# A change to a kernel

A Trainium2 kernel in raw Bass. Each change is traced through the code before it is run; then its result is given, and at the end why.

## The inputs

From the reference program:

~~~python
kernel_name = 'mk_decoder_preln_d4_seqx_r4_38baa7'
~~~

The reference program's inputs, by name, type and shape:

~~~text
x: float32 [16, 128, 256]
ctx_768: float32 [16, 128, 192]
L0_attn_Wq: float32 [256, 256]
L0_attn_bq: float32 [256]
L0_attn_Wk: float32 [256, 256]
L0_attn_bk: float32 [256]
L0_attn_Wv: float32 [256, 256]
L0_attn_bv: float32 [256]
L0_attn_Wo: float32 [256, 256]
L0_attn_bo: float32 [256]
L0_xattn_Wq: float32 [256, 256]
L0_xattn_bq: float32 [256]
L0_xattn_Wk: float32 [192, 256]
L0_xattn_bk: float32 [256]
L0_xattn_Wv: float32 [192, 256]
L0_xattn_bv: float32 [256]
L0_xattn_Wo: float32 [256, 256]
L0_xattn_bo: float32 [256]
L0_xattn_ln_gamma: float32 [256]
L0_xattn_ln_beta: float32 [256]
L0_ffn_Wr: float32 [256, 32]
L0_ffn_br: float32 [32]
L0_ffn_Wg_s: float32 [256, 128]
L0_ffn_bg_s: float32 [128]
L0_ffn_Wu_s: float32 [256, 128]
L0_ffn_bu_s: float32 [128]
L0_ffn_Wd_s: float32 [128, 256]
L0_ffn_bd_s: float32 [256]
L0_ffn_Wg: float32 [32, 256, 128]
L0_ffn_bg: float32 [32, 128]
L0_ffn_Wu: float32 [32, 256, 128]
L0_ffn_bu: float32 [32, 128]
L0_ffn_Wd: float32 [32, 128, 256]
L0_ffn_bd: float32 [32, 256]
L1_attn_W_q: float32 [256, 256]
L1_attn_W_k: float32 [256, 256]
L1_attn_W_v: float32 [256, 256]
L1_attn_W_o: float32 [256, 256]
L1_attn_centers: float32 [16, 64, 16]
L1_attn_log_scales: float32 [16, 64]
L1_attn_amplitudes: float32 [16, 64]
L1_xattn_Wq: float32 [256, 1024]
L1_xattn_Wk: float32 [192, 1024]
L1_xattn_Wv: float32 [192, 1024]
L1_xattn_Wo: float32 [1024, 256]
L1_xattn_bo: float32 [256]
L1_ffn_w_gate: float32 [1024, 256]
L1_ffn_w_up: float32 [1024, 256]
L1_ffn_w_down: float32 [256, 1024]
L2_attn_norm_w: float32 [256]
L2_attn_out_w_blk: float32 [256, 512]
L2_attn_out_b_blk: float32 [256]
L2_attn_f_in_w: float32 [1288, 256]
L2_attn_f_conv_w: float32 [768, 4]
L2_attn_f_conv_b: float32 [768]
L2_attn_f_dt_bias: float32 [8]
L2_attn_f_A_log: float32 [8]
L2_attn_f_D: float32 [8]
L2_attn_f_gnorm_w: float32 [512]
L2_attn_f_out_w: float32 [256, 512]
L2_attn_b_in_w: float32 [1288, 256]
L2_attn_b_conv_w: float32 [768, 4]
L2_attn_b_conv_b: float32 [768]
L2_attn_b_dt_bias: float32 [8]
L2_attn_b_A_log: float32 [8]
L2_attn_b_D: float32 [8]
L2_attn_b_gnorm_w: float32 [512]
L2_attn_b_out_w: float32 [256, 512]
L2_xattn_Wq: float32 [256, 512]
L2_xattn_Wk: float32 [192, 512]
L2_xattn_Wv: float32 [192, 512]
L2_xattn_Wout: float32 [512, 256]
L2_xattn_bout: float32 [256]
L2_ffn_Wg: float32 [256, 8]
L2_ffn_W1: float32 [8, 256, 512]
L2_ffn_W2: float32 [8, 512, 256]
L3_attn_proj_w: float32 [256, 256]
L3_attn_proj_b: float32 [256]
L3_attn_wq: float32 [16, 16, 16]
L3_attn_wk: float32 [16, 16, 16]
L3_xattn_Wq: float32 [256, 512]
L3_xattn_Wk: float32 [192, 512]
L3_xattn_Wv: float32 [192, 512]
L3_xattn_Wo: float32 [512, 256]
L3_xattn_bo: float32 [256]
L3_ffn_W_fc: float32 [1024, 256]
L3_ffn_b_fc: float32 [1024]
L3_ffn_A_fc: float32 [16, 256]
L3_ffn_B_fc: float32 [1024, 16]
L3_ffn_W_proj: float32 [256, 1024]
L3_ffn_b_proj: float32 [256]
L3_ffn_A_proj: float32 [16, 1024]
L3_ffn_B_proj: float32 [256, 16]
~~~

## The kernel

This version passes the check below. Parts that the changes do not touch are left out, as marked.

~~~python
from contextlib import ExitStack, contextmanager
import itertools
from itertools import count
import numpy as np
import concourse.bass as bass
from concourse import mybir
F32 = mybir.dt.float32
BF16 = mybir.dt.bfloat16
I32 = mybir.dt.int32
ALU = mybir.AluOpType
ACT = mybir.ActivationFunctionType
AX = mybir.AxisListType
# ... lines 13 to 16 left out
GROUP = 4
GROUPS = BATCH // GROUP
GT = GROUP * SEQ
TOKENS = BATCH * SEQ
# ... lines 21 to 31 left out
        self.side, self.coming, self.issued, self.mine = "left", [], [0, 0], 1
@contextmanager
def phase(k, title, signals):
# ... lines 35 to 38 left out
    with ExitStack() as stack:
        sems = {}
        for number, name in zip(mine, signals.split()):
            sems[name] = stack.enter_context(nc.semaphore(f"{title}{k.count}_{name}", num=number))
# ... lines 43 to 92 left out
        self.engine, self.sem, self.count = engine, sem, 0
# ... lines 94 to 132 left out
    for _, _, _, engine, _ in jobs:
# ... lines 134 to 137 left out
        rows, columns = jobs[n][:2]
# ... lines 139 to 196 left out
def feature_jobs(dst, weights, source, rows, width, bias=None, n0=0):
# ... lines 198 to 203 left out
def token_pairs(k, source, rows, j, weights, columns, bias=None):
# ... lines 205 to 208 left out
def residual_jobs(k, g, source, tiles, weights, bias=None):
    jobs = []
    for j in range(GROUP):
        x = k.x[:, bass.ds(g * GROUP + j, 1), :]
# ... lines 213 to 218 left out
        last = nc.vector.bn_stats(k.stats[:, j, :], source(j))
    link(last)
    for j in range(GROUP):
        last = nc.vector.bn_aggr(k.moments[:, j, :], k.stats[:, j, :])
# ... lines 223 to 228 left out
def norm_part(k, g, dst, banks=(0, 1), all_tokens=None):
    nc = k.nc
    part = Part("norm", "step measured rooted normed turned")
    def source(j):
        return k.x[:, bass.ds(g * GROUP + j, 1), :].rearrange("p o d -> p (o d)")
    @part.vector
    def _(dve, s):
# ... lines 236 to 244 left out
        if all_tokens is not None:
            nc.vector.tensor_copy(all_tokens[:, 1, bass.ds(g * GT, GT)], k.ps[:, banks[1], :])
# ... lines 247 to 256 left out
    def _(act, s):
# ... lines 258 to 261 left out
        if all_tokens is not None:
            nc.scalar.activation(all_tokens[:, 0, bass.ds(g * GT, GT)], k.ps[:, banks[0], :], ACT.Copy)
# ... lines 264 to 271 left out
def sb(k, stack, name, shape, dtype=F32):
    k.names += 1
    return stack.enter_context(k.nc.sbuf_tensor(f"{name}_{k.names}", shape, dtype, side=k.side))
# ... lines 275 to 293 left out
def l0_attn(k):
# ... lines 295 to 297 left out
    with ExitStack() as stack:
# ... lines 299 to 305 left out
        side = sb(k, stack, "side", [P, 2])
# ... lines 307 to 358 left out
        with phase(k, "attention", names) as (block, s_):
# ... lines 360 to 524 left out
            def _(act):
# ... lines 526 to 539 left out
                def take_job(job):
# ... lines 541 to 546 left out
                    elif kind == "k":
# ... lines 548 to 558 left out
                for s in slots:
# ... lines 560 to 574 left out
                    elif step is not None and step >= 2:
# ... lines 576 to 594 left out
def cross_attention(k, layer, heads, wo_name, bo_name, kept=None):
# ... lines 596 to 601 left out
    with ExitStack() as stack:
# ... lines 603 to 655 left out
        with phase(k, "cross", names) as (block, s_):
# ... lines 657 to 668 left out
            def _(pe):
                done = {"double": 0, "project": 0, "xturn": 0}
                def double_took(job):
# ... lines 672 to 675 left out
                    elif half:
# ... lines 677 to 854 left out
            def _(act):
# ... lines 856 to 897 left out
                for s in slots:
# ... lines 899 to 914 left out
                    elif step in (2, 3):
# ... lines 916 to 937 left out
class Kept:
    JOBS = [(kind, g, i) for g in range(GROUPS) for kind in ("keys", "values") for i in range(2)]
    PIECES = 3 * len(JOBS)
    def __init__(self, k, stack, layer, ring):
# ... lines 942 to 945 left out
        self.made, self.took = (stack.enter_context(nc.semaphore(f"{layer}_{m}")) for m in ("made", "took"))
        self.stored = [stack.enter_context(nc.semaphore(f"{layer}_stored{r}")) for r in range(ring)]
# ... lines 948 to 994 left out
def l0_xattn(k):
# ... lines 996 to 998 left out
    LENGTHS, OUTER, INNER = slice(0, 2 * GROUP), slice(2 * GROUP, 3 * GROUP), slice(3 * GROUP, 4 * GROUP)
    with ExitStack() as stack:
# ... lines 1001 to 1006 left out
        side = sb(k, stack, "side", [P, 2])
# ... lines 1008 to 1037 left out
        def jobs_of(s):
            g, jj = group_of(s), step_of(s)
            first, second, late = (), (), []
            if in_group(g):
                if jj < 2:
                    first, second = ("qk", g, 2 * jj), ("qk", g, 2 * jj + 1)
                elif jj == 2:
# ... lines 1045 to 1072 left out
        with phase(k, "attention", names) as (block, s_):
# ... lines 1074 to 1082 left out
            def _(pe):
# ... lines 1084 to 1100 left out
                def make(job):
# ... lines 1102 to 1111 left out
                    elif kind == "qk":
# ... lines 1113 to 1119 left out
                    elif kind == "v":
# ... lines 1121 to 1295 left out
            def _(act):
# ... lines 1297 to 1310 left out
                def take_job(job):
# ... lines 1312 to 1317 left out
                    elif kind == "k":
# ... lines 1319 to 1383 left out
def l0_ffn(k):
    nc = k.nc
    E, TOP, INNER = 32, 8, 128
    COLS = 2 * KD * INNER + DIM
    n = "L0_ffn_"
    SIZES = (4, 8, 4)
    FIRST = (0, 4, 12)
    CHUNKS = ((0,), (1, 2), (3,))
    TILES = [t * TOP + E - 1 for t in SIZES]
    BEGIN = [sum(TILES[:g]) for g in range(3)]
# ... lines 1394 to 1399 left out
    with ExitStack() as stack:
# ... lines 1401 to 1404 left out
        before = sb(k, stack, "before", [P, P])
# ... lines 1406 to 1413 left out
        rows = sb(k, stack, "rows", [P, BATCH, DIM])
# ... lines 1415 to 1420 left out
        top, total = sb(k, stack, "top", [P, 8, TOP]), sb(k, stack, "total", [P, 8])
        which, which_now = sb(k, stack, "which", [P, 8, TOP], mybir.dt.uint32), sb(k, stack, "which_now", [P, 8 * TOP])
        mine, slots = sb(k, stack, "mine", [P, E * 8]), sb(k, stack, "slots", [P, E * 8])
        is_it = sb(k, stack, "is_it", [P, GROUP * TOP, E])
        full, spare = sb(k, stack, "full", [P, E], I32), sb(k, stack, "spare", [P, E])
        ends, bases = sb(k, stack, "ends", [P, 3, E]), sb(k, stack, "bases", [P, 3, E])
        place = sb(k, stack, "place", [P, GROUP * TOP])
        index = sb(k, stack, "index", [P, FIRST[2], TOP], mybir.dt.uint32)
        share = sb(k, stack, "share", [P, FIRST[2], TOP])
        behind = sb(k, stack, "behind", [3 * E, max(TILES)])
        one_hot = sb(k, stack, "one_hot", [3 * E, ALL], BF16)
        owner = sb(k, stack, "owner", [1, ALL], I32)
        bias_parts = sb(k, stack, "bias_parts", [3 * E, DIM], BF16)
        tile_in = sb(k, stack, "tile_in", [P, 4, DIM])
        tileT = sb(k, stack, "tileT", [P, 2, DIM])
        gate, hidden, hiddenT = (sb(k, stack, m, [P, 2, INNER]) for m in ("gate", "hidden", "hiddenT"))
        tile_out = k.normed
        def index_of(tiles):
            if tiles.start >= FIRST[2]:
                return k.last_index[:, tiles.start - FIRST[2]:tiles.stop - FIRST[2], :]
            return index[:, tiles, :]
        def share_of(g):
            return k.last_share[:, :, :] if g == 2 else share[:, FIRST[g]:FIRST[g] + SIZES[g], :]
        def gate_bank(u):
            return k.ps[:, 2 + u % 2, 0:DIM]
        def hidden_bank(u):
            return k.ps[:, 4, sl(u % 2)]
        def out_bank(u):
            return k.ps[:, 5 + u % 2, 0:DIM]
        def turned_bank(m):
            return k.ps[:, m % 2, 0:DIM]
        JOBS = (("x", 0, 0), ("x", 0, 1), ("route", 0), ("rank", 0), ("shift", 0), ("own", 0), ("choose", 0),
                ("x", 1, 0), ("x", 1, 1), ("x", 2, 0), ("x", 2, 1), ("route", 1),
                ("rank", 1), ("shift", 1), ("own", 1), ("choose", 1), ("choose", 2), ("x", 3, 0), ("x", 3, 1), ("route", 2),
                ("rank", 2), ("shift", 2), ("own", 2), ("choose", 3))
        LATE = JOBS[-7:]
        LATE_AT = dict(zip(LATE, (1, 2, 4, 16, 24, 32, 38)))
        LATE_PIECES = (6, 8, 10, 12, 14, 18, 20, 22, 24, 28, 34)
        BANK = {"route": 7, "rank": 7, "shift": 0, "own": 0}
        LATE_BANK = 7
        TAKER = {"x": "act", "route": "act", "choose": "act", "rank": "dve", "shift": "dve", "own": "dve"}
        def bank_of(job):
            if job in LATE:
                return LATE_BANK
            if job[0] in BANK:
                return BANK[job[0]]
            return job[2] if job[0] == "x" else job[1] % 2
        def taken(job):
            return TAKER[job[0]], sum(TAKER[j[0]] == TAKER[job[0]] for j in JOBS[:JOBS.index(job) + 1])
        def job_before(job):
            same = [j for j in JOBS[:JOBS.index(job)] if bank_of(j) == bank_of(job)]
            return same[-1] if same else None
        def is_tile(u):
            return 0 <= u < ALL
        def group_of(m):
            return sum(m >= at for at in BEGIN) - 1
        def scatter_at(g, j):
            return (0, max(0, j - 6), BEGIN[1] + 2 + j)[g]
        def gather_at(g, j):
            return (BEGIN[1] + 36 + j, BEGIN[2] + 6 + j * 3 // 4)[g]
        COMBINED = {}
        for g in range(2):
            for t in range(FIRST[g], FIRST[g] + SIZES[g]):
                at = gather_at(g, TOP * (t - FIRST[g]) + TOP - 1) + 4
                if at + 2 < ALL:
                    for c in range(TOP):
                        COMBINED.setdefault(at + c // 3, []).append((t, c))
        LEFT = sorted(set(range(FIRST[2])) - {t for pieces in COMBINED.values() for t, _ in pieces})
        names = ("weighted split measured rooted normed step act_took dve_took made marked weighed padded indexed upped silued "
                 "multiplied hidden_turned hidden_copied downed out_taken tile_turned tile_copied combined read0 read1 read2 read3")
# ... lines 1491 to 1496 stand in the diff
            def job_made(engine, job):
                engine.wait_ge(s["made"], JOBS.index(job) + 1)
            @block.sync
            def _(sp):
                fetch_next(k, sp)
                sp.dma_start(experts[:, E, :], k.w[n + "experts"][:, E, :]).then_inc(s["weighted"], 16)
                for part in range(4):
                    at = slice(8 * part, 8 * part + 8)
                    sp.dma_start(experts[:, at, :], k.w[n + "experts"][:, at, :]).then_inc(s["weighted"], 16)
# ... lines 1506 to 1512 stand in the diff
                        sp.dma_start(tile_in[:, m % 4, :], rows_dram[g][sl(m - BEGIN[g]), :]).then_inc(s[f"read{m % 4}"], 16)
                    if m >= 7:
                        j = m - 7
                        g = group_of(j)
                        sp.wait_ge(s["out_taken"], j + 1)
                        sp.dma_start(back_dram[g][sl(j - BEGIN[g]), :], tile_out[:, j % 4, :]).then_inc(s[f"wrote{j % 4}"], 16)
                for r in range(4):
                    sp.wait_ge(s[f"wrote{r}"], 16 * len(range(r, ALL, 4)))
            @block.gpsimd
            def _(pool):
                pool.wait_ge(k.zeroed, 16 * len(rows_dram))
                for g in range(3):
                    for chunk in CHUNKS[g]:
# ... lines 1526 to 1536 stand in the diff
                        pool.wait_ge(s[f"wrote{r}"], 16 * len(range(r, BEGIN[g] + TILES[g], 4)))
                    for t in range(FIRST[g], FIRST[g] + SIZES[g]):
                        if t >= 2:
                            pool.wait_ge(s["combined"], t - 1)
                        for c in range(TOP):
                            pool.wait_ge(s["out_taken"], gather_at(g, TOP * (t - FIRST[g]) + c))
                            nc.gpsimd.indirect_dma_start(rows[:, TOP * (t % 2) + c, :], None, back_dram[g][:, :],
                                                         bass.IndirectOffsetOnAxis(index[:, t, c:c + 1], 0)).then_inc(k.gathered[t % 2], 16)
            @block.tensor
            def _(pe):
                expert_of = {}
                def make(job):
                    kind, i = job[0], job[1]
                    bank = k.ps[:, bank_of(job), :]
                    if job_before(job):
                        job_taken(pe, job_before(job))
                    if kind == "x":
                        kt = job[2]
                        pe.wait_ge(s["normed"], GROUP * i + GROUP)
                        for j in range(GROUP):
                            last = nc.tensor.transpose(bank[:, sl(j)], rows[:, GROUP * i + j, sl(kt)], k.ident[:, :])
                    elif kind == "route":
                        if i == 0:
                            landed(k, pe)
                        for j in range(SIZES[i]):
                            chunk = CHUNKS[i][j // GROUP]
                            if j % GROUP == 0:
                                job_taken(pe, ("x", chunk, 1))
                            out = bank[:, sl(j, E)]
                            nc.tensor.matmul(out, k.ones[0:1, :], br[0:1, :], start=True, stop=False)
                            for kt in range(KD):
                                last = nc.tensor.matmul(out, xT[chunk][:, kt, sl(j % GROUP)], wr[:, kt, :], start=False, stop=kt == KD - 1)
                    elif kind == "rank":
                        width = E * SIZES[i]
                        pe.wait_ge(s["marked"], i + 1)
                        nc.tensor.matmul(bank[:, 0:width], before[:, :], mine[:, 0:width], start=True, stop=True)
                        last = nc.tensor.matmul(bank[:, 256:256 + width], k.ones[:, :], mine[:, 0:width], start=True, stop=True)
                    elif kind == "shift":
                        job_taken(pe, ("rank", i))
                        nc.tensor.transpose(bank[0:3 * E, 0:P], ends[:, :, :].rearrange("p a e -> p (a e)"), k.ident[:, :])
                        last = nc.tensor.transpose(bank[0:3 * E, P:2 * P], bases[:, :, :].rearrange("p a e -> p (a e)"), k.ident[:, :])
                    elif kind == "own":
                        last = nc.tensor.matmul(bank[0:1, 256:256 + TILES[i]], k.ones[0:E, 0:1], behind[0:E, 0:TILES[i]], start=True, stop=True)
                    else:
                        pe.wait_ge(s["weighed"], (0, 1, 1, 2)[i] + 1)
                        for j in range(GROUP):
                            last = nc.tensor.transpose(bank[0:E + 1, sl(j)], chosen[:, GROUP * (i == 2) + j, :], k.ident[:, :])
                    last.then_inc(s["made"], 1)
                def weight(u, at, width):
                    if not is_tile(u):
                        return experts[:, E, at:at + width]
                    return experts[:, bass.ds(expert_of[u], 1), at:at + width].rearrange("p o d -> p (o d)")
                def turn(m):
                    if m == 0:
                        for job in (("choose", 2), ("own", 1)):
                            job_taken(pe, job)
                    if m % BATCHED == 0:
                        count = min(BATCHED, ALL - m)
                        if m <= BEGIN[2] < m + count:
                            job_taken(pe, ("own", 2))
                        _, values = nc.values_load_multi_w_load_instructions(
                            owner[0:1, m:m + count], engines=[mybir.EngineType.PE], min_val=0, max_val=E - 1,
                            skip_runtime_bounds_check_because="the owners are clamped to the last expert")
                        expert_of.update({m + j: value for j, value in enumerate(values)})
                    pe.wait_ge(s[f"read{m % 4}"], 16 * (m // 4 + 1))
                    if m >= 2:
                        pe.wait_ge(s["tile_copied"], m - 1)
                    for kt in range(KD):
                        last = nc.tensor.transpose(turned_bank(m)[:, sl(kt)], tile_in[:, m % 4, sl(kt)], k.ident[:, :])
                    last.then_inc(s["tile_turned"], 1)
                def up(u):
                    if u >= 2:
                        pe.wait_ge(s["multiplied"], u - 1)
                    t = u - ALL
# ... lines 1611 to 1626 left out
                def down(u):
                    if u >= 2:
                        pe.wait_ge(s["out_taken"], u - 1)
# ... lines 1630 to 1649 left out
            def _(act):
# ... lines 1651 to 1654 left out
                def take_job(job):
# ... lines 1656 to 1660 left out
                    elif kind == "route":
                        if i >= 1:
                            act.wait_ge(s["weighed"], i)
                        out = affinity[:, 0:SIZES[i], :].rearrange("p t e -> p (t e)")
                        source, function = bank[:, 0:E * SIZES[i]], ACT.Sigmoid
# ... lines 1666 to 1695 left out
            def _(dve):
# ... lines 1697 to 1727 left out
                def mark(g):
                    T = SIZES[g]
# ... lines 1730 to 1742 left out
                    v.tensor_copy(which_now[:, 0:T * TOP], which[:, 0:T, :].rearrange("p t c -> p (t c)"))
# ... lines 1744 to 1747 left out
                    v.tensor_tensor(share_of(g), top[:, 0:T, :], total[:, 0:T].unsqueeze(2).broadcast_to([P, T, TOP]), ALU.mult)
# ... lines 1749 to 1752 left out
                def find(g, half):
                    now = which_now[:, sl(half, GROUP * TOP)].unsqueeze(2).broadcast_to([P, GROUP * TOP, E])
                    link(v.tensor_tensor(is_it[:, :, :], now, numbers[:, :].unsqueeze(1).broadcast_to([P, GROUP * TOP, E]), ALU.is_equal))
                def rank(g):
                    T = SIZES[g]
# ... lines 1758 to 1778 left out
                    for half, chunk in enumerate(CHUNKS[g]):
                        if half:
                            find(g, half)
                        mine_now = mine_slots.rearrange("p (e t) -> p t e", e=E)[:, sl(half, GROUP), :].unsqueeze(2).broadcast_to([P, GROUP, TOP, E])
# ... lines 1783 to 1788 left out
                def own(g):
# ... lines 1790 to 1793 left out
                    v.scalar_tensor_tensor(one_hot[:, BEGIN[g]:BEGIN[g] + count], tile_number[:, 0:count], bank[0:3 * E, P:P + 1],
# ... lines 1795 to 1797 left out
                    v.tensor_scalar(owner[0:1, BEGIN[g]:BEGIN[g] + count], bank[0:1, 256:256 + count], float(E - 1), None, ALU.min).then_inc(s["dve_took"], 1)
                def take(u):
                    dve.wait_ge(s["downed"], u + 1)
                    if is_tile(u):
                        if u >= 4:
                            dve.wait_ge(s[f"wrote{u % 4}"], 16 * (u // 4))
                        v.tensor_copy(tile_out[:, u % 4, :], out_bank(u)).then_inc(s["out_taken"], 1)
                    else:
                        t = u - ALL
                        v.tensor_tensor(k.x[:, t, :], out_bank(u), k.x[:, t, :], ALU.add).then_inc(s["out_taken"], 1)
# ... lines 1808 to 1817 left out
                def combine(t, c):
                    if c == 0:
                        dve.wait_ge(k.gathered[t % 2], 16 * TOP * (t // 2 + 1))
                    last = v.scalar_tensor_tensor(k.x[:, t, :], rows[:, TOP * (t % 2) + c, :], share[:, t, c:c + 1], k.x[:, t, :], ALU.mult, ALU.add)
                    if c == TOP - 1:
# ... lines 1823 to 1848 left out
                for t in LEFT:
                    for c in range(TOP):
                        combine(t, c)
def l2_ffn(k):
    nc = k.nc
    n = "L2_ffn_"
    E, INNER, TOP = 8, 512, TOKENS // 8
    M = INNER // P
    COLS = KD * INNER + M * DIM
    TILES = BATCH + E - 1
# ... lines 1859 to 1862 left out
    with ExitStack() as stack:
# ... lines 1864 to 1866 left out
        same, earlier, before, inner, order = (sb(k, stack, m, [P, P]) for m in ("same", "earlier", "before", "inner", "order"))
# ... lines 1868 to 1872 left out
        rows = sb(k, stack, "rows", [P, BATCH, DIM])
# ... lines 1874 to 1922 left out
        with phase(k, "route", names) as (block, s), ExitStack() as more:
            for m in names2.split():
                s[m] = more.enter_context(nc.semaphore(f"experts_{m}"))
            @block.sync
            def _(sp):
# ... lines 1928 to 1930 left out
                for i in range(TILES + 4):
                    if i < TILES:
                        if i == 0:
                            sp.wait_ge(k.scattered[3], 16 * BATCH)
# ... lines 1935 to 1943 left out
            def _(pool):
                pool.wait_ge(s["normed"], BATCH)
                pool.wait_ge(s["indexed"], 1)
                for t in range(BATCH):
                    nc.gpsimd.indirect_dma_start(rows_dram[:, :], bass.IndirectOffsetOnAxis(index[:, t:t + 1], 0), rows[:, t, :], None).then_inc(k.scattered[3], 16)
                pool.wait_ge(k.scattered[3], 16 * BATCH)
            @block.tensor
            def _(pe):
# ... lines 1952 to 2003 left out
                def weight(i, at, width):
                    return experts[:, bass.ds(expert_of[i], 1), at:at + width].rearrange("p o d -> p (o d)")
# ... lines 2006 to 2061 left out
            def _(dve):
# ... lines 2063 to 2075 left out
                link(v.memset(counts[:, :], float(TOP)))
# ... lines 2077 to 2086 left out
                for i in range(STEPS):
# ... lines 2088 to 2092 left out
                    link(v.scalar_tensor_tensor(passed[:, :], count_bank, float(TOP), candidate[:, :].bitcast(F32), ALU.is_ge, ALU.mult))
# ... lines 2094 to 2098 left out
                link(v.tensor_scalar(need[:, :], above_bank, -1.0, float(TOP), ALU.mult, ALU.add))
# ... lines 2100 to 2152 left out
def l3_ffn(k):
    nc = k.nc
    INNER, RANK = 1024, 16
# ... lines 2156 to 2353 left out
def l1_attn(k):
# ... lines 2355 to 2360 left out
    with ExitStack() as stack:
# ... lines 2362 to 2376 left out
        TOP, LAST = 8, BATCH - GROUP
        expert_rows = sb(k, stack, "expert_rows", [P, 2, TOP, DIM])
# ... lines 2379 to 2412 left out
        with phase(k, "affinity", names) as (block, s):
# ... lines 2414 to 2428 left out
            def _(pe):
# ... lines 2430 to 2461 left out
                def make(job):
# ... lines 2463 to 2471 left out
                    elif kind in "qk":
# ... lines 2473 to 2477 left out
                    elif kind == "v":
# ... lines 2479 to 2482 left out
                    elif kind == "pool":
# ... lines 2484 to 2489 left out
                    elif kind == "project":
# ... lines 2491 to 2516 left out
            def _(act):
# ... lines 2518 to 2540 left out
                for g in SLOTS:
                    for work in slot_work(g):
                        if work[0] == "round":
                            raise_round(work)
                        elif "act" in takers(work):
# ... lines 2546 to 2552 left out
            def _(dve):
# ... lines 2554 to 2569 left out
                            v.tensor_tensor(key_centers[rows, t, :], centers[rows, t, :], key_scales[rows, R * t + r, :], ALU.mult)
                            last = v.tensor_tensor(key_where[rows, t, :], where[rows, t, :], key_scales[rows, R * t + r, :], ALU.mult)
                    dve.wait_ge(s["summed"], 1)
                    v.tensor_tensor(shift[:, :].rearrange("p (t r) -> p r t", t=T), lengths, scales[:, :].rearrange("p (t r) -> p r t", t=T), ALU.mult)
                    link(last)
                    for t in range(T):
                        half = slice(R * t, R * t + R)
                        last = v.tensor_tensor(key_scales[:, half, :], key_lengths[:, :, t, :], key_scales[:, half, :], ALU.mult)
                    link(last)
                    link(v.tensor_copy(shift_parts[:, :, :], key_scales[:, :, :]))
                    link(v.tensor_tensor(rest[:, :, :], key_scales[:, :, :], shift_parts[:, :, :], ALU.subtract))
                    link(v.tensor_copy(shift_parts[64:P, :, :], rest[64:P, :, :]))
                    link(v.tensor_tensor(key_scales[96:P, :, :], rest[96:P, :, :], shift_parts[96:P, :, :], ALU.subtract))
                    v.tensor_copy(shift_parts[96:P, :, :], key_scales[96:P, :, :]).then_inc(s["prepared"], 1)
                def cap(work):
                    _, kind, g, t = work
                    at = ROUNDS.index(work)
                    for half in range(2):
                        dve.wait_ge(s["exped"], R * at + 2 * half + 2)
                        tile = (near_k if kind == "k" else near_q)[:, R * t + 2 * half:R * t + 2 * half + 2, :]
                        v.tensor_scalar(tile, tile, 1.0, None, ALU.min).then_inc(s["capped"], 2)
                def row(g, j):
                    return k.x[:, GROUP * g + j, :]
                def measure(g):
                    for j in range(GROUP):
                        last = v.bn_stats(k.stats[:, j, :], row(g, j))
                    link(last)
                    for j in range(GROUP):
                        last = v.bn_aggr(k.moments[:, j, :], k.stats[:, j, :])
                    link(last)
                    if g:
                        dve.wait_ge(s["rooted"], g)
                    link(v.tensor_scalar(k.rstd[:, :], k.moments[:, :, 1], LN_EPS, None, ALU.add))
                    v.reciprocal(k.rstd[:, :], k.rstd[:, :]).then_inc(s["measured"], 1)
                def norm(g):
                    dve.wait_ge(s["rooted"], g + 1)
                    if g:
                        job_made(dve, ("x", g - 1, KD - 1))
                    for j in range(GROUP):
                        last = v.tensor_scalar(k.normed[:, j, :], row(g, j), k.moments[:, j, 0:1], k.rstd[:, j:j + 1], ALU.subtract, ALU.mult)
                    last.then_inc(s["normed"], 1)
                def take(job):
                    kind, g, i = job
                    job_made(dve, job)
                    source = bank(job)
                    if kind == "v":
                        last = v.tensor_copy(values[g % 2][:, i, :, 0:D], source[:, 0:DIM].rearrange("p (h d) -> p h d", d=D))
                    elif kind == "project":
                        last = v.tensor_tensor(row(g, i), source[:, 0:DIM], row(g, i), ALU.add)
                    elif kind == "pool":
                        for side in range(2):
                            rows = sl(side, C)
                            found = source[rows, 0:2 * VW * PAIRS].rearrange("p (a d) -> p a d", d=2 * VW)
                            by = amplitude[rows, :].unsqueeze(2).broadcast_to([C, PAIRS, D])
                            v.tensor_tensor(pooled[rows, i, :, sl(side, D)], found[:, :, VW * side:VW * side + D], by, ALU.mult)
                            last = v.tensor_tensor(sums[rows, i, :, sl(side, D)],
                                                   found[:, :, VW * side + D:VW * side + VW].broadcast_to([C, PAIRS, D]), by, ALU.mult)
                    elif kind == "sum":
                        last = v.tensor_scalar(share[:, i, :], source, 1e-6, None, ALU.add)
                    else:
                        link(v.reciprocal(share[:, i, :], share[:, i, :]))
                        last = v.tensor_tensor(oT[:, i, :], source, share[:, i, :], ALU.mult)
                    last.then_inc(s["dve_took"], 1)
                    if kind == "sum":
                        job_taken(dve, job)
# ... lines 2635 to 2641 stand in the diff
                    else:
                        link(last)
                for g in SLOTS:
                    later = g + 2 if 0 <= g + 2 < GROUPS else None
                    steps = [] if later is None else [norm, measure]
                    for work in slot_work(g):
                        if len(steps) == 2 and work[0] in ("pool", "v", "x"):
                            steps.pop()(later)
                        if len(steps) == 1 and work[0] in ("v", "x"):
                            steps.pop()(later)
                        if work[0] == "round":
                            cap(work)
                            at = ROUNDS.index(work)
                            if at < 2 * GROUP:
                                for c in range(TOP // 2):
                                    combine(at // 2, at % 2 * (TOP // 2) + c)
                            if at == 2 * GROUP - 1:
                                dve.wait_ge(s["combined"], GROUP)
                        elif work[0] == "x" and work == ("x", 0, 0):
                            prepare()
                        elif "dve" in takers(work):
                            if work == ("v", 0, 0):
                                dve.wait_ge(s["cleared"], 4)
                            take(work)
            @block.gpsimd
            def _(pool):
                for t in range(2):
                    nc.gpsimd.memset(values[t][:, :, :, :], 1.0).then_inc(s["cleared"], 1)
                nc.gpsimd.memset(pooled[:, :, :, :], 0.0).then_inc(s["cleared"], 1)
                nc.gpsimd.memset(sums[:, :, :, :], 0.0).then_inc(s["cleared"], 1)
                for job in COPIES:
                    kind, g, i = job
                    job_taken(pool, job)
                    rows, found = (qT, q2) if kind == "q" else (kT, k2)
                    nc.gpsimd.tensor_tensor(found[g % 2][:, i, :], rows[g % 2][:, i, :], rows[g % 2][:, i, :], ALU.mult).then_inc(s["squared"], 1)
                    for last in {3: (0, 1), 6: (2,), 7: (3,)}.get(COPIES.index(job), ()):
# ... lines 2678 to 2685 stand in the diff
    M = INNER // P
    CHUNK = 512
    HALVES = INNER // CHUNK
    UNITS = GROUP * HALVES
    DEEP = 3
    n = "L1_ffn_"
    with ExitStack() as stack:
        wg, a = weights(k, stack, n + "w_gate", KD, INNER)
        yield a
        wu, b = weights(k, stack, n + "w_up", KD, INNER)
        wd, c = weights(k, stack, n + "w_down", M, DIM)
        ternary = [sb(k, stack, f"ternary{i}", [P, 2 * INNER], BF16) for i in range(3)]
        size = sb(k, stack, "size", [P, 3, 3])
        identb = sb(k, stack, "identb", [P, P], BF16)
        rows = [sb(k, stack, "rows", [P, GROUP, INNER]) for _ in range(2)]
        junk = rows[1][:, 0:2, :].rearrange("p a b -> p (a b)")
        gate = sb(k, stack, "gate", [P, DEEP, CHUNK])
        rounded_x = sb(k, stack, "rounded_x", [P, GROUP, DIM], BF16)
        xTb = [sb(k, stack, "xTb", [P, KD, GT], BF16) for _ in range(2)]
        rounded = [sb(k, stack, "rounded", [P, GROUP, INNER], BF16) for _ in range(2)]
        hiddenT = sb(k, stack, "hiddenT", [P, M, GT], BF16)
        peak, inverse = sb(k, stack, "peak", [P, GROUP]), sb(k, stack, "inverse", [P, GROUP])
        factor = [sb(k, stack, "factor", [P, 2, GROUP]) for _ in range(2)]
        down_factor = [sb(k, stack, "down_factor", [P, GROUP]) for _ in range(2)]
        flat = [w[:, :, :].rearrange("p a b -> p (a b)") for w in (wg, wu, wd)]
        kept = k.kept["L2_xattn"]
        kept_tables = kept.tables_in(wg)
        staging = wu[:, :, :].rearrange("p r (n c) -> p r n c", n=2)
        def kept_in(slot):
            return range(4 * slot, 4 * slot + 4) if slot < GROUPS else ()
        def kept_banks(job):
            if job % 2 == 0:
                return [k.ps[:, n, :] for n in (6, 7)]
            u = UNITS * (job // 4) + UNITS - DEEP
            return [gate_bank(u), up_bank(u)]
        def jobs_of(slot):
            if slot < 0:
                return [("x", 0)]
            jobs = [("x", slot + 1)] if slot + 1 < GROUPS else []
            if slot == 0:
                jobs.append(("spread",))
            if slot >= 1:
                jobs += [("hidden", slot - 1, i) for i in range(M // 2)] + [("down", slot - 1, i) for i in range(GROUP // 2)]
            return jobs
        JOBS = [job for slot in range(-1, GROUPS + 1) for job in jobs_of(slot)]
        TAKER = {"x": "act", "hidden": "act", "spread": "dve", "down": "dve"}
        def bank(job):
            return k.ps[:, 6 + JOBS.index(job) % 2, :]
        def gate_bank(u):
            return k.ps[:, u % DEEP, :]
        def up_bank(u):
            return k.ps[:, DEEP + u % DEEP, :]
        names = ("late_up late_down late_context step summed summed_up summed_down spread ternary measured rooted rounded_x made act_took dve_took "
                 "gated upped silued multiplied scaled rounded rounded_last")
        with phase(k, "ternary", names) as (block, s):
            def job_made(engine, job):
                engine.wait_ge(s["made"], JOBS.index(job) + 1)
            def job_taken(engine, job):
                by = TAKER[job[0]]
                engine.wait_ge(s[f"{by}_took"], sum(TAKER[j[0]] == by for j in JOBS[:JOBS.index(job) + 1]))
            @block.sync
            def _(sp):
                for name, pairs in (("late_up", b), ("late_down", c)):
                    for dst, src in pairs:
                        sp.dma_start(dst, src).then_inc(s[name], 16)
# ... lines 2751 to 2758 left out
            def _(pe):
# ... lines 2760 to 2771 left out
                def make(job):
# ... lines 2773 to 2785 left out
                    elif job[0] == "spread":
                        pe.wait_ge(s["summed_down"], 1)
                        last = nc.tensor.matmul(out[:, 0:1], k.ones[:, :], size[:, 2, 0:1], start=True, stop=True)
                    elif job[0] == "hidden":
# ... lines 2790 to 2987 left out
def l2_attn(k):
    nc = k.nc
    INNER, STATE, HEADS, WIDTH, TAPS = 512, 128, 8, 64, 4
# ... lines 2991 to 2996 left out
    with ExitStack() as stack:
# ... lines 2998 to 3096 left out
        with phase(k, "scan", names) as (block, s):
# ... lines 3098 to 3102 left out
            def _(pe):
# ... lines 3104 to 3148 left out
                def pair_bank(u, i):
                    use = 9 * u + i
                    if use >= 2:
# ... lines 3152 to 3154 left out
                        elif at <= GROUP:
# ... lines 3156 to 3203 left out
                def leave(u, j):
                    if j >= 2:
                        need(pe, "added", GROUP * u + j - 1)
                    elif is_unit(u + 1):
# ... lines 3208 to 3465 left out
def l3_attn(k):
# ... lines 3467 to 3477 left out
    with ExitStack() as stack:
# ... lines 3479 to 3489 left out
        with ExitStack() as inner:
# ... lines 3491 to 3497 left out
            with phase(k, "split", names) as (block, s):
# ... lines 3499 to 3557 left out
                def _(dve):
# ... lines 3559 to 3589 left out
                    def combine(g):
                        dve.wait_ge(k.gathered[2 + g], 16 * GROUP)
# ... lines 3592 to 3650 left out
                def _(pool):
                    for r in range(4):
                        pool.wait_ge(k.wrote[r], 16 * len(range(r, k.tiles_back, 4)))
                    for t in range(BATCH):
                        nc.gpsimd.indirect_dma_start(expert_rows[:, t, :], None, k.expert_back[:, :],
                                                     bass.IndirectOffsetOnAxis(k.place_back[:, t:t + 1], 0)).then_inc(k.gathered[2 + t // GROUP], 16)
# ... lines 3657 to 3914 left out
        rows = sl(h % 8, 16)
# ... lines 3916 to 3923 left out
        w[n + m] = i[n + m].T
    n = "L2_attn_"
    w[n + "norm_w"], w[n + "out_b"] = columns(i[n + "norm_w"]), np.repeat(row(i[n + "out_b_blk"]), P, axis=0)
    one = np.zeros((2, 3, 8, 2, 8), np.float32)
    for number in range(2):
        one[number, :, :, number, :] = np.eye(8)
    w[n + "select"] = np.repeat(one.reshape(48, 16, 1), P, axis=2)
    for name, source in (("A", "A_log"), ("dt_bias", "dt_bias")):
        w[n + name] = np.repeat(np.concatenate([row(i[f"{n}{d}_{source}"]) for d in "fb"], axis=1), P, axis=0)
    for number, d in enumerate("fb"):
        m = n + d + "_"
        w[m + "in_w"], w[m + "out_w"] = i[m + "in_w"].T, i[m + "out_w"]
        w[m + "block_w"] = i[n + "out_w_blk"][:, sl(number, DIM)].T
        w[m + "gnorm_w"], w[m + "conv_b"] = columns(i[m + "gnorm_w"]), columns(i[m + "conv_b"])
        w[m + "conv_w"] = i[m + "conv_w"].reshape(6, P, 4).transpose(1, 0, 2)
        w[m + "D"] = columns(np.repeat(i[m + "D"], 64))
        w[m + "mask"] = np.tri(P, dtype=np.float32).T if d == "f" else np.tri(P, dtype=np.float32)
    n = "L3_attn_"
    w[n + "proj_w"] = i[n + "proj_w"].T
    w[n + "proj_b"], w[n + "proj_b_all"] = columns(i[n + "proj_b"]), np.repeat(row(i[n + "proj_b"]), P, axis=0)
    for m in ("wq", "wk"):
        blocks = np.zeros((2, P, P), np.float32)
        for h in range(16):
            blocks[h // 8, sl(h % 8, 16), sl(h % 8, 16)] = i[n + m][h]
        w[n + m] = blocks.reshape(2 * P, P)
def layers(k):
    stages = [l0_attn(k), l0_xattn(k), l0_ffn(k), l1_attn(k), cross_attention(k, "L1_xattn", 16, "L1_xattn_Wo", "L1_xattn_bo"),
              l1_ffn(k), l2_attn(k), cross_attention(k, "L2_xattn", 8, "L2_xattn_Wout", "L2_xattn_bout", k.kept["L2_xattn"]), l2_ffn(k), l3_attn(k),
              cross_attention(k, "L3_xattn", 8, "L3_xattn_Wo", "L3_xattn_bo", k.kept["L3_xattn"]), l3_ffn(k)]
    k.coming = next(stages[0])
    first_loads(k)
    for i, stage in enumerate(stages):
        k.mine = i % 2
        k.due = k.issued[k.mine]
        if i + 1 < len(stages):
            k.side = ("right", "left")[i % 2]
            k.coming = next(stages[i + 1])
        k.side = ("left", "right")[i % 2]
        next(stage, None)
def first_loads(k):
    w = k.w
    x = w["x"].rearrange("b t d -> t b d")
    with phase(k, "load", "loaded") as (block, s):
        @block.sync
        def _(sp):
            first = [(k.x[:, 0:GROUP, :], x[:, 0:GROUP, :]), (k.ident[:, :], w["ident"]), (k.ones[:, :], w["ones"])]
            for dst, src in first:
                sp.dma_start(dst, src).then_inc(s["loaded"], 16)
            rest = [(k.x[:, sl(g, GROUP), :], x[:, sl(g, GROUP), :]) for g in range(1, GROUPS)]
            rest += [(k.ctxT[:, 0, :], w["ctxT"][0:P, :]), *((k.ctxT[sl(n, CTX - P), 1, :], w["ctxT"][P:CTX, :]) for n in range(2))]
            k.coming = k.coming + rest
            fetch_next(k, sp)
            sp.wait_ge(s["loaded"], 16 * len(first))
def build(nc, w, out):
    with ExitStack() as stack:
        k = Core(nc, w)
        free = sorted(nc.free_semaphores)[-2 * SIGNALS:]
        k.banks = (free[:SIGNALS], free[SIGNALS:])
        k.ps = stack.enter_context(nc.psum_tensor("ps", [P, 8, 512], F32))
        k.x = sb(k, stack, "x", [P, BATCH, DIM])
        k.ctxT = sb(k, stack, "ctxT", [P, 2, TOKENS])
        k.zeros = sb(k, stack, "zeros", [P, DIM])
        k.routed = [nc.dram_tensor(f"routed_rows{g}", (t * P, DIM), F32, kind="Internal").ap() for g, t in enumerate((63, 95, 63))]
        k.zeroed = stack.enter_context(nc.semaphore("zeroed"))
        k.scattered = [stack.enter_context(nc.semaphore(f"scattered{g}")) for g in range(4)]
# ... lines 3989 to 3994 stand in the diff
        k.ident = sb(k, stack, "ident", [P, P])
        k.ones = sb(k, stack, "ones", [P, P])
        k.stats = sb(k, stack, "stats", [P, GROUP, 6])
        k.moments = sb(k, stack, "moments", [P, GROUP, 2])
        k.rstd = sb(k, stack, "rstd", [P, GROUP])
        k.last_index = sb(k, stack, "last_index", [P, GROUP, 8], mybir.dt.uint32)
        k.last_share = sb(k, stack, "last_share", [P, GROUP, 8])
        k.place_back = sb(k, stack, "place_back", [P, BATCH], mybir.dt.uint32)
        k.share_back = sb(k, stack, "share_back", [P, BATCH])
        k.wrote = [stack.enter_context(nc.semaphore(f"wrote{r}")) for r in range(4)]
        k.loaded = [stack.enter_context(nc.semaphore(f"tables_loaded{i}")) for i in range(2)]
        k.out = out
        layers(k)
def pad_heads(a, axis):
    a = np.moveaxis(a, axis, -1)
    b = np.zeros(a.shape[:-1] + (16, PAD), a.dtype)
    b[..., :16] = a.reshape(a.shape[:-1] + (16, 16))
    return np.ascontiguousarray(np.moveaxis(b.reshape(a.shape[:-1] + (16 * PAD,)), -1, axis))
def columns(b):
    return np.ascontiguousarray(b.reshape(-1, P).T)
def row(b):
    return b.reshape(1, -1)
def padded(a):
    return np.concatenate([a, np.zeros((P - len(a), a.shape[1]), a.dtype)])
def wo_order(a, heads, width):
    per = P // width
    order = [(u // per * 4 + i) * per + u % per for u in range(heads // 4) for i in range(4)]
    return a.reshape(heads, width, -1)[order].reshape(heads * width, -1)
def lay_out(i):
    i = {n: np.asarray(a) for n, a in i.items()}
    w = {"x": i["x"], "ctxT": i["ctx_768"].reshape(TOKENS, CTX).T,
         "ident": np.eye(P, dtype=np.float32), "ones": np.ones((P, P), np.float32)}
    future = (np.arange(P)[None, :] > np.arange(P)[:, None]).astype(np.int32)
    w["future"] = np.repeat(future[:, None, :], 4, axis=1)
    n = "L0_attn_"
    for m in "qkvo":
        w[n + "W" + m] = i[n + "W" + m]
    w[n + "bq"], w[n + "bk"] = columns(i[n + "bq"]), columns(i[n + "bk"])
    for m in ("bv", "bo"):
        w[n + m] = np.repeat(row(i[n + m]), P, axis=0)
    w["side"] = np.tile(np.repeat(np.eye(2, dtype=np.float32), 16, axis=0), (4, 1))
    for n in ("L1_xattn_", "L2_xattn_", "L3_xattn_"):
        for m in ("Wq", "Wk", "Wv", "Wo", "Wout", "bo", "bout"):
            if n + m in i:
                w[n + m] = i[n + m] if m[0] == "W" else np.repeat(row(i[n + m]), P, axis=0)
            if n + m in i and m in ("Wo", "Wout"):
                w[n + m] = wo_order(i[n + m], len(i[n + m]) // 64, 64)
    lay_out_rest(i, w)
    return {n: np.ascontiguousarray(a) for n, a in w.items()}
def kernel(**inputs):
    import concourse.bacc as bacc
    from concourse.bass_utils import run_bass_kernel_spmd
    arrays = {f"in_{n}": a for n, a in lay_out(inputs).items()}
    nc = bacc.Bacc("TRN2", target_bir_lowering=False, num_devices=1)
    w = {n[3:]: nc.dram_tensor(n, a.shape, mybir.dt.from_np(a.dtype), kind="ExternalInput").ap() for n, a in arrays.items()}
    out = nc.dram_tensor("out_0_dram", (BATCH, SEQ, DIM), F32, kind="ExternalOutput").ap()
    build(nc, w, out)
    return run_bass_kernel_spmd(nc, [arrays], core_ids=[0]).results[0]["out_0_dram"]
~~~

## The check

Each version is built for the chip and then run in the instruction-level simulator with its race detector on. The run must end, and the outputs must be finite and agree with the reference within bounds. A version can fail by a data race, a semaphore race, a deadlock, NaN or inf, wrong values, a read of memory that it has not written, or a refusal by the build. The simulator fills memory that was never written with NaN and refuses most reads of bytes that still belong to an earlier tile.

## Change 1, to the kernel above

~~~diff
--- before.py
+++ after.py
@@ -1491,6 +1491,9 @@
         with phase(k, "experts", names) as (block, s), ExitStack() as more:
             for r in range(4):
                 s[f"wrote{r}"] = more.enter_context(nc.semaphore(f"experts_wrote{r}"))
+            def first_scattered(engine):
+                for side in range(2):
+                    engine.wait_ge(k.paced[side], 16 * SIZES[0] * TOP // 2)
             def job_taken(engine, job):
                 by, at = taken(job)
                 engine.wait_ge(s[f"{by}_took"], at)
@@ -1506,7 +1509,9 @@
                 for m in range(ALL + 7):
                     if m < ALL:
                         g = group_of(m)
-                        if m == BEGIN[g]:
+                        if m == 0:
+                            first_scattered(sp)
+                        elif m == BEGIN[g]:
                             sp.wait_ge(k.scattered[g], 16 * TOP * SIZES[g])
                         if m >= 4:
                             sp.wait_ge(s["tile_turned"], m - 3)
@@ -1526,11 +1531,16 @@
                         pool.wait_ge(s["indexed"], chunk + 1)
                         for t in range(GROUP * chunk, GROUP * chunk + GROUP):
                             for c in range(TOP):
+                                landed_on = k.scattered[g]
                                 if g:
                                     pool.wait_ge(s["out_taken"], scatter_at(g, TOP * (t - FIRST[g]) + c))
+                                else:
+                                    landed_on = k.paced[c % 2]
+                                    pool.wait_ge(landed_on, 16 * ((TOP * t + c) // 2))
                                 nc.gpsimd.indirect_dma_start(rows_dram[g][:, :], bass.IndirectOffsetOnAxis(index_of(slice(t, t + 1))[:, 0, c:c + 1], 0),
-                                                             rows[:, t, :], None).then_inc(k.scattered[g], 16)
-                for g in range(3):
+                                                             rows[:, t, :], None).then_inc(landed_on, 16)
+                first_scattered(pool)
+                for g in range(1, 3):
                     pool.wait_ge(k.scattered[g], 16 * TOP * SIZES[g])
                 for g in range(2):
                     for r in range(4):
@@ -2635,7 +2645,8 @@
                 def combine(i, c):
                     t = LAST + i
                     if c == 0:
-                        dve.wait_ge(k.gathered[t % 2], 16 * TOP * (t // 2 + 1))
+                        for side in range(2):
+                            dve.wait_ge(k.paced[side], 8 * TOP * (GROUP + i + 1))
                     last = v.scalar_tensor_tensor(k.x[:, t, :], expert_rows[:, i % 2, c, :], k.last_share[:, i, c:c + 1], k.x[:, t, :], ALU.mult, ALU.add)
                     if c == TOP - 1:
                         last.then_inc(s["combined"], 1)
@@ -2678,8 +2689,9 @@
                         if last >= 2:
                             pool.wait_ge(s["combined"], last - 1)
                         for c in range(TOP):
+                            pool.wait_ge(k.paced[c % 2], 16 * ((TOP * (GROUP + last) + c) // 2))
                             nc.gpsimd.indirect_dma_start(expert_rows[:, last % 2, c, :], None, k.last_rows[:, :],
-                                                         bass.IndirectOffsetOnAxis(k.last_index[:, last, c:c + 1], 0)).then_inc(k.gathered[last % 2], 16)
+                                                         bass.IndirectOffsetOnAxis(k.last_index[:, last, c:c + 1], 0)).then_inc(k.paced[c % 2], 16)
 def l1_ffn(k):
     nc = k.nc
     INNER = 1024
@@ -3989,6 +4001,7 @@
         k.scan = {m: stack.enter_context(nc.semaphore(f"scan_{m}")) for m in (
             "took_raw normed_x pool_step weighted mixed skipped multiplied squared square_sums meant scaled left added".split())}
         k.kept = {layer: Kept(k, stack, layer, ring) for layer, ring in (("L2_xattn", 2), ("L3_xattn", 4))}
+        k.paced = [stack.enter_context(nc.semaphore(f"paced{r}")) for r in range(2)]
         k.gathered = [stack.enter_context(nc.semaphore(f"gathered{r}")) for r in range(6)]
         k.xT = sb(k, stack, "xT", [P, KD, GT])
         k.normed = sb(k, stack, "normed", [P, GROUP, DIM])
~~~

### Trace

**Step 1. Hunks.**
- Hunk 1 adds `first_scattered(engine)`: waits on `k.paced[0]` and `k.paced[1]` for `16 * SIZES[0] * TOP // 2`.
- Hunk 2: the SP stream at `m == 0` calls it instead of waiting on `k.scattered[0]`.
- Hunk 3: pool scatters of group 0 increment `k.paced[c % 2]` and wait on it before each issue. Groups 1 and 2 keep `k.scattered[g]`. The pool's closing waits become `first_scattered(pool)` plus groups 1 and 2.
- Hunk 4: `combine` in `l1_attn` on DVE waits on both `paced` semaphores instead of `gathered[t % 2]`.
- Hunk 5: the late gathers into `expert_rows[:, last % 2, c, :]` wait on and increment `k.paced[c % 2]`.
- Hunk 6 allocates two semaphores in `build`.

**Step 2. Group 0 scatter counts.** `CHUNKS[0] = (0,)`, so t runs 0..3 and c runs 0..7, giving 32 scatters with 16 on each side. The wait before scatter n = 8t + c is `16 * (n // 2)`.
- n=0 (side 0): wait 0. n=1 (side 1): wait 0.
- n=2 (side 0): wait 16, one earlier scatter on side 0. n=3: wait 16 on side 1.
- n=17 (t=2, c=1): wait 128. Earlier side 1 scatters are n=1,3..15, eight of them, 128.
- n=31: wait 240. Earlier side 1 scatters number 15, 240.

Each threshold equals exactly the full sum of the increments already issued on that side. At most one scatter per side is in flight. The final value is 256, and `16 * 4 * 8 // 2` is 256, so `first_scattered` needs all 32.

**Step 3. Can a wait be met by a mixture of increments?** The Trainium skill's DMA page warns that two DMAs in flight on one semaphore let early engine completions of the later one fill the count for the earlier. Here a second DMA on a side is not issued until the side's total has arrived, so no partial mixture is possible. The two sides overlap but use different semaphores. The value 256 needs the sixteenth DMA's whole 16. The increment stays 16 per DMA, as required.

**Step 4. Does SP read DRAM rows too early?** At m=0, `group_of(0)` is 0 and `BEGIN[0]` is 0. The old condition was true there, and the new first branch takes it. At `m == BEGIN[1]` and `m == BEGIN[2]` the `elif` keeps `scattered[1]` at 16*8*8 = 1024 and `scattered[2]` at 512. The scatters with g=1 and g=2 still increment those: `landed_on = k.scattered[g]` is replaced only in the `else`. The SP reads of `rows_dram[0]` therefore follow all 32 scatters.

**Step 5. Reuse of `rows`.** The pool's first gather writes `rows[:, 0, :]` and up, which are scatter sources of tokens 0..15. Before it stand `first_scattered(pool)` and the waits for g=1,2. Group 0 is covered by the first, the others by `range(1, 3)`. Nothing is lost when 0 leaves the loop.

Does any other engine wait on `k.scattered[0]`? None of the printed lines do. Parts of the PE, ACT and DVE bodies are left out, so this rests on printed lines.

**Step 6. Could the pacing deadlock the pool in the experts phase?** The new waits depend only on scatters already issued on the same queue. Those complete without any engine's help once descriptors exist. Then the group 1 scatters wait on `out_taken`, starting at `scatter_at(1, 0) = 0`. Tile m=0 needs only the group 0 scatters, which precede them in the pool's stream. No cycle appears.

**Step 7. Late gathers.** The pool left the experts phase having waited for 256 on both sides. For gather (last, c) the wait is `16 * ((8 * (4 + last) + c) // 2)`.
- last=0, c=0: 16*16 = 256, already true. c=1: 33//2=16, 256 on side 1.
- last=0, c=2: 17*16 = 272, after gather c=0 adds 16. c=7: 39//2=19, 304 on side 1, three gathers earlier, 256+48.
- last=2, c=0: 48//2=24, 384. Side 0 had 256 + 4*16*2 = 384.
- last=3, c=7: 63//2=31, 496. Side 1 before it is 256 + 15*16 = 496.

The final value is 512 per side.

**Step 8. The `combine` wait.** It is `8 * TOP * (GROUP + i + 1)` = 64*(5+i).
- i=0: 320 = 256 + four gathers per side.
- i=1: 384.
- i=3: 512, the final value.

All even c land on side 0 and all odd on side 1, four each. The loop waits on both sides at c=0, so every one of the eight rows of `expert_rows[:, i % 2]` has landed. Can gathers of tile i+1 fill the count for tile i? The gather of tile i+1 on a side is not issued until the side's total reaches 64*(4+i+1), the same number, so no.

**Step 9. Write after read on `expert_rows`.** last=2 rewrites slot 0. The printed guard `pool.wait_ge(s["combined"], last - 1)` asks for 1, the combine of i=0, before the c loop; last=3 asks for 2. The guard is unchanged.

**Step 10. Could pool pacing stall `l1_attn`?** Gathers for 0 and 1 follow COPIES index 3, for 2 index 6, for 3 index 7. The pool now sits until most gathers finish before the next `squared`. The added waits depend only on DMA completion. The `combined` waits come before them as earlier, and the DVE's combine of i waits for gathers of i only. Delay, not a cycle.

**Step 11. Is the old semaphore still consistent?** `gathered[0]` and `gathered[1]` are incremented by tokens t=0..11 in the experts phase. The last wait, t=11, is 16*8*6 = 768, reached by six tokens per parity. The layer 1 increments are gone along with the only printed waits for t=12..15. `l3_attn` uses `gathered[2 + g]`, indices 2..5, untouched.

**Step 12. Names and space.** `landed_on` and `side` are local integers or handles in their functions. `first_scattered` is defined before the SP and pool bodies call it. `k.paced` is created before `layers(k)`. Printed persistent semaphores: zeroed 1, scattered 4, scan 13, kept 10, gathered 6, wrote 4, loaded 2, together 40, now 42. The experts phase names 27 and adds four. The chip has 256, while `SIGNALS`, `names2` and the reserved share are not printed, so the exact room cannot be formed. Two more is small growth. No SBUF or PSUM byte changes.

**Step 13. Weighing.** The riskiest access is the DVE read of `expert_rows` under a semaphore now shared by scatters and gathers. It is closed by the pacing line `pool.wait_ge(k.paced[c % 2], 16 * ((TOP * (GROUP + last) + c) // 2))` with the wait on both sides. The remaining risk is a left-out wait on `scattered[0]` or a shortage of semaphores. The forecast is that the version passes.

Verdict before the run: it passes the check (chance of passing: 88 in 100).

### Result

The version passed the check.

## Why change 1 passed

A near version failed with a semaphore race:

~~~text
SemaphoreRace: Pool (I-6288) waits for semaphore $101 scattered0 >= 16, which can be met by Pool (I-6282) (incremented it to 16) and also by Pool (I-6285) (incremented it to 32): on hardware the wait may pass after either.
~~~

From that version to this one (the hunks that bear on the fault; 4 others are left out):

~~~diff
--- before.py
+++ after.py
@@ -1527,12 +1532,14 @@
                         for t in range(GROUP * chunk, GROUP * chunk + GROUP):
                             for c in range(TOP):
-                                at = TOP * (t - FIRST[g]) + c
+                                landed_on = k.scattered[g]
                                 if g:
-                                    pool.wait_ge(s["out_taken"], scatter_at(g, at))
-                                if at >= 2:
-                                    pool.wait_ge(k.scattered[g], 16 * (at - 1))
+                                    pool.wait_ge(s["out_taken"], scatter_at(g, TOP * (t - FIRST[g]) + c))
+                                else:
+                                    landed_on = k.paced[c % 2]
+                                    pool.wait_ge(landed_on, 16 * ((TOP * t + c) // 2))
                                 nc.gpsimd.indirect_dma_start(rows_dram[g][:, :], bass.IndirectOffsetOnAxis(index_of(slice(t, t + 1))[:, 0, c:c + 1], 0),
-                                                             rows[:, t, :], None).then_inc(k.scattered[g], 16)
-                for g in range(3):
+                                                             rows[:, t, :], None).then_inc(landed_on, 16)
+                first_scattered(pool)
+                for g in range(1, 3):
                     pool.wait_ge(k.scattered[g], 16 * TOP * SIZES[g])
                 for g in range(2):
@@ -2684,8 +2690,7 @@
                             pool.wait_ge(s["combined"], last - 1)
                         for c in range(TOP):
-                            if c >= 2:
-                                pool.wait_ge(k.gathered[last % 2], 16 * (TOP * ((LAST + last) // 2) + c - 1))
+                            pool.wait_ge(k.paced[c % 2], 16 * ((TOP * (GROUP + last) + c) // 2))
                             nc.gpsimd.indirect_dma_start(expert_rows[:, last % 2, c, :], None, k.last_rows[:, :],
-                                                         bass.IndirectOffsetOnAxis(k.last_index[:, last, c:c + 1], 0)).then_inc(k.gathered[last % 2], 16)
+                                                         bass.IndirectOffsetOnAxis(k.last_index[:, last, c:c + 1], 0)).then_inc(k.paced[c % 2], 16)
 def l1_ffn(k):
     nc = k.nc
@@ -3997,4 +4002,5 @@
             "took_raw normed_x pool_step weighted mixed skipped multiplied squared square_sums meant scaled left added".split())}
         k.kept = {layer: Kept(k, stack, layer, ring) for layer, ring in (("L2_xattn", 2), ("L3_xattn", 4))}
+        k.paced = [stack.enter_context(nc.semaphore(f"paced{r}")) for r in range(2)]
         k.gathered = [stack.enter_context(nc.semaphore(f"gathered{r}")) for r in range(6)]
         k.xT = sb(k, stack, "xT", [P, KD, GT])
~~~

The riskiest place is the pacing of indirect DMAs that share a semaphore. The change holds because each paced wait in the pool's stream asks for everything already issued on its side, so an increment that a wait on another engine does not count comes after those that it counts. The scatter of group 0 runs `pool.wait_ge(landed_on, 16 * ((TOP * t + c) // 2))` with `landed_on = k.paced[c % 2]`. For t=0, c=2 that is 16, and only c=0 has incremented side 0; for t=3, c=7 it is 240, after fifteen DMAs on side 1. One DMA per side is in flight, so one increment alone completes each threshold. The late gathers continue the count from 256 to 512 per side in the same way.

The near version kept two DMAs in flight on one semaphore: `if at >= 2` then `pool.wait_ge(k.scattered[g], 16 * (at - 1))`. At at=2 it asks for 16 while two scatters have been issued. The message says just that: the wait on scattered0 >= 16 can be met by I-6282 or by I-6285. The late gathers had the same form in `16 * (TOP * ((LAST + last) // 2) + c - 1)`; no run shows them failing.

The deciding rule is in the message, and the Trainium skill's DMA page supports it: with two DMAs in flight on one semaphore, early engine completions of the later one can fill the count of the earlier. The simulator's pass does not settle the chip.

The trace in hindsight. The forecast was right. Steps 2, 3 and 7 decided it: they ran the thresholds (16 and 240 for scatters, 272 to 496 for late gathers) and found each equal to the full sum issued on that side, with one DMA in flight. That is what the near version lacked. Step 5 rested on printed lines for other waits on `k.scattered[0]`, and step 12 could not form the total of semaphores, since `SIGNALS` is not printed. The pass settles both doubts for this version: the build found room and the run ended.

To carry over. When a change paces DMAs by semaphore, check that every increment a wait does not count is ordered after the wait or after the increments that it counts; a sliding window of two DMAs that nothing orders needs two semaphores, each with one in flight.
